# A change to a kernel

A Trainium2 kernel in raw Bass. Each change is traced through the code before it is run; then its result is given, and at the end why.

## The inputs

From the reference program:

~~~python
kernel_name = 'mk_flamingo_gated_d1_seqx_r8_9343a5'
~~~

The reference program's inputs, by name, type and shape:

~~~text
x: float32 [8, 128, 512]
ctx_4096: float32 [8, 128, 512]
mask_BxSxS2_ff1: float32 [8, 128, 128]
g_xattn: float32 [1]
g_ffn: float32 [1]
L0_xattn_wq: float32 [512, 4096]
L0_xattn_wk: float32 [512, 1024]
L0_xattn_wv: float32 [512, 1024]
L0_xattn_wo: float32 [4096, 512]
L0_ffn_W_gate: float32 [1376, 512]
L0_ffn_W_up: float32 [1376, 512]
L0_ffn_W_down: float32 [512, 1376]
~~~

## The kernel

This version passes the check below. Parts that the changes do not touch are left out, as marked.

~~~python
from contextlib import ExitStack
import concourse.bass as bass
from concourse import mybir
P = 128
F32 = mybir.dt.float32
F32R = mybir.dt.float32r
ALU = mybir.AluOpType
ACT = mybir.ActivationFunctionType
AX_X = mybir.AxisListType.X
LN_EPS = 1e-5
MASKED = -1e9
NO_BOUND = 3e38
# ... lines 13 to 25 left out
):
    B, S, DM = x.shape
    KC = DM // P
    G = wq.shape[0]
    HPG = wo.shape[2] // DM
    FC = w_ffn.shape[0]
    HALF = B // 2
    ROWS = HALF * S
    UNITS = G * B
    GU = KC * 2 * P
    assert S == P and ROWS == 512 and DM == 512 and HPG * P == 512 and B == 8 and FC % 2 == 1
    with ExitStack() as ctx:
        def sb(name, shape, dt=F32):
            return ctx.enter_context(nc.sbuf_tensor(name, shape, dt))
        def sem(name):
            return ctx.enter_context(nc.semaphore(name))
        xn_hi = sb("xn_hi", [P, 2, KC, ROWS], F32R)
        xn_lo = sb("xn_lo", [P, 2, KC, ROWS], F32R)
        c_hi = sb("c_hi", [P, B * KC * P], F32R)
        c_lo = sb("c_lo", [P, B * KC * P], F32R)
# ... lines 46 to 49 left out
        wo_hi = sb("wo_hi", [P, HPG, DM], F32R)
        wo_lo = sb("wo_lo", [P, HPG, DM], F32R)
# ... lines 52 to 55 left out
        ot_hi = sb("ot_hi", [P, HPG * P], F32R)
        ot_lo = sb("ot_lo", [P, HPG * P], F32R)
        acc = sb("acc", [P, B, DM])
        wq_raw = sb("wq_raw", [P, HPG * KC * P])
        wkv_raw = sb("wkv_raw", [P, KC * 2 * P])
        wo_raw = sb("wo_raw", [P, HPG * DM])
        q_rot = sb("q_rot", [P, 2, HPG, ROWS])
        k_rot = sb("k_rot", [P, B, P])
        k_rows = sb("k_rows", [P, P])
        bound = sb("bound", [P, B, S])
        tables = sb("tables", [P, 4, P])
        cos_q, sin_q, cos_k, sin_k = (tables[:, n, :] for n in range(4))
        idn = sb("idn", [P, P])
        q_swap = sb("q_swap", [P, ROWS])
        q_c = sb("q_c", [P, ROWS])
        q_s = sb("q_s", [P, ROWS])
# ... lines 72 to 78 stand in the diff
        stats = sb("stats", [P, B, 6])
        meanvar = sb("meanvar", [P, B, 2])
        vareps = sb("vareps", [P, B])
        rstd = sb("rstd", [P, B])
        minus_half = sb("minus_half", [P, B])
        gate_in = sb("gate_in", [P, 2])
        gate_tanh = sb("gate_tanh", [P, 2])
        bank = [ctx.enter_context(nc.psum_tensor(f"bank{n}", [P, 512], F32)) for n in range(8)]
        ps_q = [bank[0], bank[1]]
# ... lines 88 to 96 stand in the diff
        fw_hi = [c_hi[:, n * FW:(n + 1) * FW] for n in range(2)]
        fw_lo = [c_lo[:, n * FW:(n + 1) * FW] for n in range(2)]
        silu = [q_c, q_s]
        hid = [prob[:, n, :, :].rearrange("p h k -> p (h k)") for n in range(2)]
        hid_hi = [pt_hi, ot_hi]
        hid_lo = [pt_lo, ot_lo]
        consts_in = sem("consts_in")
        x_in = [sem(f"x_in{b}") for b in range(B)]
# ... lines 105 to 113 stand in the diff
        ln_stats, ln_aggr, ln_var, ln_rstd, ln_rows = (sem(n) for n in ("ln_stats", "ln_aggr", "ln_var", "ln_rstd", "ln_rows"))
        half_ok = sem("half_ok")
        xt_done, xn_hi_ok, xn_lo_ok = sem("xt_done"), sem("xn_hi_ok"), sem("xn_lo_ok")
        bound_cmp, bound_ok, tanh_ok = sem("bound_cmp"), sem("bound_ok"), sem("tanh_ok")
        q_done, q_swap_ok, q_cos_ok, q_sin_ok, q_rot_ok = (
            sem(n) for n in ("q_done", "q_swap_ok", "q_cos_ok", "q_sin_ok", "q_rot_ok"))
        kv_done, k_cos_ok, k_sin_ok, k_rows_ok, kt_done, k_rot_ok = (
            sem(n) for n in ("kv_done", "k_cos_ok", "k_sin_ok", "k_rows_ok", "kt_done", "k_rot_ok"))
        v_hi_ok, v_lo_ok = sem("v_hi_ok"), sem("v_lo_ok")
        s_done, s_bound_ok, s_max_ok, exp_ok, rinv_ok, prob_ok = (
            sem(n) for n in ("s_done", "s_bound_ok", "s_max_ok", "exp_ok", "rinv_ok", "prob_ok"))
        pt_done, pt_hi_ok, pt_lo_ok = sem("pt_done"), sem("pt_hi_ok"), sem("pt_lo_ok")
# ... lines 126 to 133 stand in the diff
            return ap.bitcast(F32)
        def c_part(t, b):
            return t[:, b * KC * P:(b + 1) * KC * P]
        def xn_part(t, b):
            return t[:, b // HALF, :, (b % HALF) * P:(b % HALF + 1) * P]
        def chunks(ap):
            return ap.rearrange("p (k r) -> p k r", k=KC)
# ... lines 141 to 150 left out
        def mlp_steps(engine, step):
            for half in range(2):
                step(0, half, 0)
                with engine.Fori(0, (FC - 3) // 2) as i:
                    for j in (1, 2):
                        step(i, half, j)
                for f in (FC - 2, FC - 1):
                    step(0, half, f)
        def fw_loads(i, t0):
            return (i + (t0 // 2 + 1)) * 16
        block = ctx.enter_context(nc.Block())
        @block.sync
# ... lines 163 to 180 stand in the diff
            with sp.Fori(0, G - 1) as g:
                sp.wait_ge(wq_hi_ok, g * HPG + HPG)
                sp.wait_ge(wq_lo_ok, g * HPG + HPG)
                sp.dma_start(wq_raw[:, :], wq[g + 1]).then_inc(wq_in, 16)
                sp.wait_ge(wkv_hi_ok, g + 1)
                sp.wait_ge(wkv_lo_ok, g + 1)
                sp.dma_start(wkv_raw[:, :], wkv[g + 1]).then_inc(wkv_in, 16)
# ... lines 188 to 221 stand in the diff
        def _(pe):
            def product(out_ps, lhs, rhs, first=True, last=True):
                (lh, ll), (rh, rl) = lhs, rhs
                pe.matmul(out_ps, lh, rh, start=first, stop=False)
                pe.matmul(out_ps, lh, rl, start=False, stop=False)
# ... lines 227 to 238 stand in the diff
                    mm = product(ps[:, :], (wq_hi[:, head, k, :], wq_lo[:, head, k, :]),
                                 (xn_hi[:, half, k, :], xn_lo[:, half, k, :]), k == 0, k == KC - 1)
                if KC - 1 in parts:
                    mm.then_inc(q_done, 1)
            def project_kv(b):
                for k in range(KC):
                    c = slice((b * KC + k) * P, (b * KC + k + 1) * P)
                    mm = product(ps_kv, (c_hi[:, c], c_lo[:, c]), (wkv_hi[:, k, :], wkv_lo[:, k, :]),
                                 k == 0, k == KC - 1)
                mm.then_inc(kv_done, 1)
            def scores(b):
                for h in range(HPG):
# ... lines 251 to 258 stand in the diff
                    pe.wait_ge(wkv_hi_ok, 1)
                    pe.wait_ge(wkv_lo_ok, 1)
# ... lines 261 to 290 stand in the diff
                for h in range(HPG):
                    mm = pe.transpose(ps_pt[:, h * P:(h + 1) * P], prob[:, b % 2, h, :], idn[:, :])
                mm.then_inc(pt_done, 1)
                if not (last and b == B - 1):
                    nb = (b + 1) % B
                    pe.wait_ge(q_rot_ok, u + (4 * ((b + 1) // 4) + 4))
                    pe.wait_ge(k_rot_ok, u + (b + 2))
                    scores(nb)
                n = b + LEAD_Q
                project = not last or n < B
                if project:
                    if n >= B:
                        pe.wait_ge(wq_hi_ok, g * HPG + (HPG + min(n - B, HPG - 1) + 1))
                        pe.wait_ge(wq_lo_ok, g * HPG + (HPG + min(n - B, HPG - 1) + 1))
# ... lines 305 to 310 stand in the diff
                pe.wait_ge(v_lo_ok, u + (b + 1))
                product(ps_o[:, :], (v_hi[:, b, :], v_lo[:, b, :]), (pt_hi[:, :], pt_lo[:, :])).then_inc(o_done, 1)
# ... lines 313 to 323 stand in the diff
                        pe.wait_ge(wkv_hi_ok, g + 2)
# ... lines 325 to 356 stand in the diff
                first, last = j == 0, j == FC - 1
                if not (half == 1 and last):
                    if last:
                        pe.wait_ge(xn_hi_ok, 2 * B)
                        pe.wait_ge(xn_lo_ok, 2 * B)
# ... lines 362 to 368 stand in the diff
                pe.wait_ge(dn_lo_ok, t + 1)
                if t0 == 0:
                    pe.wait_ge(xn_lo_ok, 2 * B)
                elif first:
                    pe.wait_ge(y_ok, HALF)
                for r in range(HALF):
# ... lines 375 to 381 stand in the diff
            def split_c(b):
                act.wait_ge(c_in[b], 16)
                act.activation(c_part(c_hi, b), q_rot[:, b // HALF, b % HALF, :], ACT.Copy).then_inc(c_hi_ok, 1)
            def split_wq(h, g16):
                act.wait_ge(wq_in, g16)
                act.activation(wq_hi[:, h, :, :].rearrange("p k r -> p (k r)"),
                               wq_raw[:, h * KC * P:(h + 1) * KC * P], ACT.Copy).then_inc(wq_hi_ok, 1)
            def split_wkv(g16):
                act.wait_ge(wkv_in, g16)
# ... lines 391 to 397 stand in the diff
                act.activation(q_swap[0:P // 2, :], ps[P // 2:P, :], ACT.Copy)
                act.activation(q_swap[P // 2:P, :], ps[0:P // 2, :], ACT.Copy).then_inc(q_swap_ok, 1)
            def take_v(b, n):
                act.wait_ge(kv_done, n + 1)
                act.activation(v_hi[:, b, :], ps_kv[:, P:2 * P], ACT.Copy).then_inc(v_hi_ok, 1)
            def take_kt(b, n):
                act.wait_ge(kt_done, n + 1)
                act.activation(k_rot[:, b, :], ps_kt, ACT.Copy).then_inc(k_rot_ok, 1)
            def exponentials(par, n):
                act.wait_ge(s_max_ok, n + 1)
                for h in range(HPG):
# ... lines 409 to 437 stand in the diff
                act.wait_ge(pt_done, u + (b + 1))
                act.activation(pt_hi[:, :], ps_pt[:, :], ACT.Copy).then_inc(pt_hi_ok, 1)
                if b == 0:
# ... lines 441 to 450 stand in the diff
                if not last or b + 3 < B:
                    take_kt((b + 3) % B, u + (b + 3))
                n = b + LEAD_KV
                if not last or n < B:
                    take_v(n % B, u + n)
                if not last:
                    if 1 <= b <= HPG:
# ... lines 458 to 481 stand in the diff
            def sub(out_lo, whole, hi):
                return dve.tensor_tensor(out_lo, whole, f32(hi), ALU.subtract)
            def ln_stat(b, total):
                dve.bn_stats(stats[:, b, :], acc[:, b, :]).then_inc(ln_stats, 1)
                dve.wait_ge(ln_stats, total + 1)
                dve.bn_aggr(meanvar[:, b, :], stats[:, b, :]).then_inc(ln_aggr, 1)
                dve.wait_ge(ln_aggr, total + 1)
# ... lines 489 to 500 stand in the diff
                lo, up = slice(0, P // 2), slice(P // 2, P)
                dve.tensor_tensor(k_s[:, lo], ps_kv[:, up], sin_k[:, lo], ALU.mult)
                dve.tensor_tensor(k_s[:, up], ps_kv[:, lo], sin_k[:, up], ALU.mult).then_inc(k_sin_ok, 1)
                dve.wait_ge(k_cos_ok, n + 1)
                dve.wait_ge(k_sin_ok, n + 1)
                dve.wait_ge(kt_done, n)
                dve.tensor_tensor(k_rows[:, :], k_c[:, :], k_s[:, :], ALU.add).then_inc(k_rows_ok, 1)
            def split_v(b, n):
                sub(v_lo[:, b, :], ps_kv[:, P:2 * P], v_hi[:, b, :]).then_inc(v_lo_ok, 1)
# ... lines 510 to 513 left out
            def rope_q(ps, n):
                dve.wait_ge(q_swap_ok, n + 1)
                dve.wait_ge(q_rot_ok, n)
                dve.tensor_tensor(heads(q_c[:, :]), heads(ps[:, :]), over_heads(cos_q), ALU.mult).then_inc(q_cos_ok, 1)
                dve.tensor_tensor(heads(q_s[:, :]), heads(q_swap[:, :]), over_heads(sin_q), ALU.mult).then_inc(q_sin_ok, 1)
            def row_max(b, par, n):
                dve.wait_ge(s_done, n + 1)
                dve.tensor_tensor(heads(ps_s[:, :]), heads(ps_s[:, :]), over_heads(bound[:, b, :]),
                                  ALU.max).then_inc(s_bound_ok, 1)
                dve.wait_ge(s_bound_ok, n + 1)
                dve.tensor_reduce(nmax[:, par, :], heads(ps_s[:, :]), AX_X, ALU.min).then_inc(s_max_ok, 1)
# ... lines 525 to 558 stand in the diff
                sub(pt_lo[:, :], ps_pt[:, :], pt_hi[:, :]).then_inc(pt_lo_ok, 1)
                more = not (last and b == B - 1)
# ... lines 561 to 574 stand in the diff
                n = b + LEAD_KV
                if not last or n < B:
                    rope_k(u + n)
# ... lines 578 to 589 stand in the diff
            def step(i, half, j):
                t0 = half * FC + j
                t, par = i * 2 + t0, t0 % 2
# ... lines 593 to 606 stand in the diff
        @block.gpsimd
        def _(pool):
            def sub(out_lo, whole, hi):
                return pool.tensor_tensor(out_lo, whole, f32(hi), ALU.subtract)
            def split_c(b):
                pool.wait_ge(c_hi_ok, b + 1)
                sub(c_part(c_lo, b), q_rot[:, b // HALF, b % HALF, :], c_part(c_hi, b)).then_inc(c_lo_ok, 1)
            def ln_power(b, total):
                pool.wait_ge(ln_var, total + 1)
                pool.tensor_tensor(rstd[:, b:b + 1], vareps[:, b:b + 1], minus_half[:, b:b + 1],
                                   ALU.pow).then_inc(ln_rstd, 1)
            def split_wq(h, count):
                pool.wait_ge(wq_hi_ok, count)
                sub(wq_lo[:, h, :, :].rearrange("p k r -> p (k r)"), wq_raw[:, h * KC * P:(h + 1) * KC * P],
                    wq_hi[:, h, :, :].rearrange("p k r -> p (k r)")).then_inc(wq_lo_ok, 1)
            def add_q(half, head, n):
                pool.wait_ge(q_cos_ok, n + 1)
                pool.wait_ge(q_sin_ok, n + 1)
                pool.tensor_tensor(q_rot[:, half, head, :], q_c[:, :], q_s[:, :], ALU.add).then_inc(q_rot_ok, 1)
            def normalise(par, n):
                pool.wait_ge(rinv_ok, n + 1)
                p4 = prob[:, par, :, :]
                pool.tensor_tensor(p4, p4, rinv[:, par, :].unsqueeze(2).broadcast_to([P, HPG, P]),
                                   ALU.mult).then_inc(prob_ok, 1)
# ... lines 631 to 644 stand in the diff
                pool.wait_ge(gu_hi_ok, t + 1)
                sub(fw_lo[par][:, 0:GU], fw_raw[par][:, 0:GU], fw_hi[par][:, 0:GU]).then_inc(gu_lo_ok, 1)
            def slot(g, b, last):
                u = g * B
                if b == 0:
# ... lines 650 to 675 stand in the diff
    ang = np.arange(n_rows, dtype=np.float32)[:, None] * inv_freq[None, :].astype(np.float32)
    cos, sin = np.cos(ang), np.sin(ang)
    cos = np.concatenate([cos, cos], axis=1)
    sin = np.concatenate([-sin, sin], axis=1)
    by = -1.0 / np.sqrt(np.float64(dim))
    return np.stack([cos.T * by, sin.T * by, cos, sin]).astype(np.float32)
def kernel(x, ctx_4096, mask_BxSxS2_ff1, g_xattn, g_ffn, L0_xattn_wq, L0_xattn_wk, L0_xattn_wv, L0_xattn_wo,
# ... lines 683 to 686 left out
    x, c, mask, g_x, g_f, wq, wk, wv, wo, w_gate, w_up, w_down = (
        np.asarray(a) for a in (x, ctx_4096, mask_BxSxS2_ff1, g_xattn, g_ffn, L0_xattn_wq, L0_xattn_wk,
                                L0_xattn_wv, L0_xattn_wo, L0_ffn_W_gate, L0_ffn_W_up, L0_ffn_W_down))
    B, S, DM = x.shape
    KC, G = DM // P, wk.shape[1] // P
    HPG = wq.shape[1] // (G * P)
    F = w_gate.shape[0]
    FC = -(-F // P)
# ... lines 695 to 701 left out
    w_ffn = np.concatenate([chunked(w_gate).reshape(FC, P, KC * P), chunked(w_up).reshape(FC, P, KC * P), down], axis=2)
# ... lines 703 to 723 left out
~~~

## The check

Each version is built for the chip and then run in the instruction-level simulator with its race detector on. The run must end, and the outputs must be finite and agree with the reference within bounds. A version can fail by a data race, a semaphore race, a deadlock, NaN or inf, wrong values, a read of memory that it has not written, or a refusal by the build. The simulator fills memory that was never written with NaN and refuses most reads of bytes that still belong to an earlier tile.

## Change 1, to the kernel above

~~~diff
--- before.py
+++ after.py
@@ -72,7 +72,7 @@
         k_c = sb("k_c", [P, P])
         k_s = sb("k_s", [P, P])
         prob = sb("prob", [P, 2, HPG, P])
-        xn = sb("xn", [P, DM])
+        xn = sb("xn", [P, 2, DM])
         nmax = sb("nmax", [P, 2, HPG])
         rsum = sb("rsum", [P, 2, HPG])
         rinv = sb("rinv", [P, 2, HPG])
@@ -88,9 +88,9 @@
         ps_kv = bank[2][:, 0:2 * P]
         ps_s, ps_pt, ps_o, ps_wo = bank[3], bank[4], bank[5], bank[6]
         ps_kt = bank[7][:, 0:P]
-        ps_x = [bank[6], bank[7]]
-        ps_gate = [bank[0], bank[1]]
-        ps_up = [bank[4], bank[5]]
+        ps_x = [[bank[6], bank[5]], [bank[7], bank[7]]]
+        ps_gate = [bank[0], bank[4]]
+        ps_up = [bank[1], bank[5]]
         ps_y = [bank[2], bank[3], bank[6], bank[7]]
         fw_raw = [wq_raw, wo_raw]
         FW = GU + DM
@@ -105,9 +105,10 @@
         c_in = [sem(f"c_in{b}") for b in range(B)]
         mask_in, gates_in = sem("mask_in"), sem("gates_in")
         wq_in, wkv_in, wo_in = sem("wq_in"), sem("wkv_in"), sem("wo_in")
-        fw_in = [sem("fw_in0"), sem("fw_in1")]
+        gu_in = [sem("gu_in0"), sem("gu_in1")]
+        dn_in = [sem("dn_in0"), sem("dn_in1")]
         out_stored = sem("out_stored")
-        c_hi_ok, c_lo_ok = sem("c_hi_ok"), sem("c_lo_ok")
+        c_hi_ok, c_lo_ok, c_lo_dve_ok = sem("c_hi_ok"), sem("c_lo_ok"), sem("c_lo_dve_ok")
         wq_hi_ok, wq_lo_ok = sem("wq_hi_ok"), sem("wq_lo_ok")
         wkv_hi_ok, wkv_lo_ok = sem("wkv_hi_ok"), sem("wkv_lo_ok")
         wo_hi_ok, wo_lo_ok = sem("wo_hi_ok"), sem("wo_lo_ok")
@@ -126,8 +127,8 @@
         o_done, ot_hi_ok, ot_lo_ok = sem("o_done"), sem("ot_hi_ok"), sem("ot_lo_ok")
         wo_done, acc_ok = sem("wo_done"), sem("acc_ok")
         gu_hi_ok, gu_lo_ok, dn_hi_ok, dn_lo_ok = (sem(n) for n in ("gu_hi_ok", "gu_lo_ok", "dn_hi_ok", "dn_lo_ok"))
-        gate_done, up_done, silu_ok, hid_ok, hid_hi_ok, hid_lo_ok, down_done, y_ok = (
-            sem(n) for n in ("gate_done", "up_done", "silu_ok", "hid_ok", "hid_hi_ok", "hid_lo_ok", "down_done", "y_ok"))
+        gate_done, up_done, silu_ok, hid_ok, hid_hi_ok, hid_lo_ok, y_done, y_ok = (
+            sem(n) for n in ("gate_done", "up_done", "silu_ok", "hid_ok", "hid_hi_ok", "hid_lo_ok", "y_done", "y_ok"))
         LEAD_Q = HALF + 1
         LEAD_KV = HALF
         def f32(ap):
@@ -163,18 +164,21 @@
         def _(sp):
             def load_c(b):
                 sp.dma_start(q_rot[:, b // HALF, b % HALF, :], ctx_t[b].rearrange("p k r -> p (k r)")).then_inc(c_in[b], 16)
+            def load_x(b):
+                sp.dma_start(acc[:, b, :], x[b]).then_inc(x_in[b], 16)
+            for b in range(HALF):
+                load_x(b)
+            sp.dma_start(idn[:, :], ident).then_inc(consts_in, 16)
+            sp.dma_start(wq_raw[:, :], wq[0]).then_inc(wq_in, 16)
             load_c(0)
             sp.dma_start(wkv_raw[:, :], wkv[0]).then_inc(wkv_in, 16)
-            sp.dma_start(acc[:, 0, :], x[0]).then_inc(x_in[0], 16)
-            sp.dma_start(idn[:, :], ident).then_inc(consts_in, 16)
+            load_x(HALF)
             sp.dma_start(tables[:, :, :], rope.rearrange("n p r -> p n r")).then_inc(consts_in, 16)
             for b in range(1, HALF):
                 load_c(b)
-                sp.dma_start(acc[:, b, :], x[b]).then_inc(x_in[b], 16)
-            sp.dma_start(wq_raw[:, :], wq[0]).then_inc(wq_in, 16)
+                load_x(HALF + b)
             sp.dma_start(bound[:, :, :], mask).then_inc(mask_in, 16)
             for b in range(HALF, B):
-                sp.dma_start(acc[:, b, :], x[b]).then_inc(x_in[b], 16)
                 load_c(b)
             sp.dma_start(gate_in[:, :], gates).then_inc(gates_in, 16)
             sp.dma_start(wo_raw[:, :], wo[0]).then_inc(wo_in, 16)
@@ -188,34 +192,39 @@
                 sp.wait_ge(wo_hi_ok, g * HPG + HPG)
                 sp.wait_ge(wo_lo_ok, g * HPG + HPG)
                 sp.dma_start(wo_raw[:, :], wo[g + 1]).then_inc(wo_in, 16)
+            def load_gu(f, par):
+                sp.dma_start(fw_raw[par][:, 0:GU], w_ffn[f][:, 0:GU]).then_inc(gu_in[par], 16)
+            def load_dn(f, par):
+                sp.dma_start(fw_raw[par][:, GU:FW], w_ffn[f][:, GU:FW]).then_inc(dn_in[par], 16)
+            def load_fw(t, f, par):
+                sp.wait_ge(gu_hi_ok, t - 1)
+                sp.wait_ge(gu_lo_ok, t - 1)
+                load_gu(f, par)
+                sp.wait_ge(dn_hi_ok, t - 1)
+                sp.wait_ge(dn_lo_ok, t - 1)
+                load_dn(f, par)
+            def store(half):
+                for b in range(half * HALF, (half + 1) * HALF):
+                    sp.wait_ge(y_ok, b + 1)
+                    sp.dma_start(out[b], acc[:, b, :]).then_inc(out_stored, 16)
             sp.wait_ge(wq_hi_ok, G * HPG)
             sp.wait_ge(wq_lo_ok, G * HPG)
-            sp.dma_start(fw_raw[0][:, 0:FW], w_ffn[0]).then_inc(fw_in[0], 16)
+            load_gu(0, 0)
+            load_dn(0, 0)
             sp.wait_ge(wo_hi_ok, G * HPG)
             sp.wait_ge(wo_lo_ok, G * HPG)
-            sp.dma_start(fw_raw[1][:, 0:FW], w_ffn[1]).then_inc(fw_in[1], 16)
-            def load_fw(t, f, par):
-                sp.wait_ge(dn_hi_ok, t - 1)
-                sp.wait_ge(dn_lo_ok, t - 1)
-                sp.wait_ge(gu_hi_ok, t - 1)
-                sp.wait_ge(gu_lo_ok, t - 1)
-                sp.dma_start(fw_raw[par][:, 0:FW], w_ffn[f]).then_inc(fw_in[par], 16)
-            def store(half):
-                for j in range(HALF):
-                    b = half * HALF + j
-                    sp.wait_ge(y_ok, b + 1)
-                    sp.dma_start(out[b], acc[:, b, :]).then_inc(out_stored, 16)
+            load_gu(1, 1)
+            load_dn(1, 1)
             with sp.Fori(0, (FC - 3) // 2) as i:
-                for j in (0, 1):
-                    load_fw(i * 2 + (2 + j), i * 2 + (2 + j), j)
+                for j in (2, 3):
+                    load_fw(i * 2 + j, i * 2 + j, j % 2)
             load_fw(FC - 1, FC - 1, (FC - 1) % 2)
-            for f in range(2):
+            for f in range(3):
                 load_fw(FC + f, f, (FC + f) % 2)
             store(0)
             with sp.Fori(0, (FC - 3) // 2) as i:
-                for j in (0, 1):
-                    load_fw(i * 2 + (FC + 2 + j), i * 2 + (2 + j), (FC + j) % 2)
-            load_fw(2 * FC - 1, FC - 1, (2 * FC - 1) % 2)
+                for j in (3, 4):
+                    load_fw(i * 2 + (FC + j), i * 2 + j, (FC + j) % 2)
             store(1)
             sp.wait_ge(out_stored, 16 * B)
         @block.tensor
@@ -227,12 +236,14 @@
                 return pe.matmul(out_ps, ll, rh, start=False, stop=last)
             def transpose_xn(b, total):
                 pe.wait_ge(ln_rows, total + 1)
-                if total > 0:
+                if total < B:
+                    if total > 1:
+                        pe.wait_ge(xn_lo_ok, total - 1)
+                else:
                     pe.wait_ge(xn_lo_ok, total)
-                if total >= B:
                     pe.wait_ge(k_rot_ok, UNITS - B + min(b + 5, B))
                 for k in range(KC):
-                    mm = pe.transpose(ps_x[total // B][:, k * P:(k + 1) * P], xn[:, k * P:(k + 1) * P], idn[:, :])
+                    mm = pe.transpose(ps_x[total // B][b % 2][:, k * P:(k + 1) * P], xn[:, b % 2, k * P:(k + 1) * P], idn[:, :])
                 mm.then_inc(xt_done, 1)
             def project_q(n, head, half, ps, parts):
                 for k in parts:
@@ -251,8 +262,22 @@
                     q = q_rot[:, b // HALF, h, (b % HALF) * P:(b % HALF + 1) * P]
                     mm = pe.matmul(ps_s[:, h * P:(h + 1) * P], q, k_rot[:, b, :], start=True, stop=True)
                 mm.then_inc(s_done, 1)
-            pe.wait_ge(consts_in, 32)
-            for n in range(LEAD_KV):
+            def transpose_k(n):
+                pe.wait_ge(k_rows_ok, n + 1)
+                if not (isinstance(n, int) and n == 0):
+                    pe.wait_ge(k_rot_ok, n)
+                pe.transpose(ps_kt, k_rows[:, :], idn[:, :]).then_inc(kt_done, 1)
+            pe.wait_ge(consts_in, 16)
+            for b in range(HALF):
+                transpose_xn(b, b)
+            pe.wait_ge(xn_hi_ok, HALF)
+            pe.wait_ge(xn_lo_ok, HALF)
+            for n in range(HPG):
+                pe.wait_ge(wq_hi_ok, n + 1)
+                pe.wait_ge(wq_lo_ok, n + 1)
+                if n >= 2:
+                    pe.wait_ge(q_cos_ok, n - 1)
+                project_q(n, n, 0, ps_q[n % 2], range(KC))
                 pe.wait_ge(c_hi_ok, n + 1)
                 pe.wait_ge(c_lo_ok, n + 1)
                 if n == 0:
@@ -261,30 +286,44 @@
                 else:
                     pe.wait_ge(v_lo_ok, n)
                 project_kv(n)
-                transpose_xn(n, n)
                 if n > 0:
-                    pe.wait_ge(k_rows_ok, n)
-                    if n > 1:
-                        pe.wait_ge(k_rot_ok, n - 1)
-                    pe.transpose(ps_kt, k_rows[:, :], idn[:, :]).then_inc(kt_done, 1)
-            pe.wait_ge(xn_hi_ok, HALF)
-            pe.wait_ge(xn_lo_ok, HALF)
-            for n in range(HPG):
-                pe.wait_ge(wq_hi_ok, n + 1)
-                pe.wait_ge(wq_lo_ok, n + 1)
-                if n >= 2:
-                    pe.wait_ge(q_cos_ok, n - 1)
-                project_q(n, n, 0, ps_q[n % 2], range(KC))
-                transpose_xn(HALF + n, HALF + n)
+                    transpose_k(n - 1)
+                    transpose_xn(HALF + n - 1, HALF + n - 1)
+            transpose_xn(B - 1, B - 1)
             pe.wait_ge(q_rot_ok, HPG)
             pe.wait_ge(k_rot_ok, 1)
             scores(0)
             pe.wait_ge(xn_hi_ok, B)
             pe.wait_ge(xn_lo_ok, B)
-            pe.wait_ge(c_hi_ok, B)
-            pe.wait_ge(c_lo_ok, B)
             pe.wait_ge(q_cos_ok, HPG - 1)
             project_q(HPG, 0, 1, ps_q[HPG % 2], range(KC))
+            pe.wait_ge(c_hi_ok, B)
+            pe.wait_ge(c_lo_ok, B - 2)
+            pe.wait_ge(c_lo_dve_ok, 2)
+            def project_out(g, b):
+                n = g * B + (b + 1)
+                pe.wait_ge(ot_hi_ok, n)
+                pe.wait_ge(ot_lo_ok, n)
+                for h in range(HPG):
+                    if b == 0:
+                        pe.wait_ge(wo_hi_ok, g * HPG + (h + 1))
+                        pe.wait_ge(wo_lo_ok, g * HPG + (h + 1))
+                    c = slice(h * P, (h + 1) * P)
+                    mm = product(ps_wo[:, :], (ot_hi[:, c], ot_lo[:, c]), (wo_hi[:, h, :], wo_lo[:, h, :]),
+                                 h == 0, h == HPG - 1)
+                mm.then_inc(wo_done, 1)
+            def gate_or_up(which, ps, done, t, half, par):
+                pe.wait_ge(gu_hi_ok, t + 1)
+                pe.wait_ge(gu_lo_ok, t + 1)
+                for k in range(KC):
+                    c = slice((which * KC + k) * P, (which * KC + k + 1) * P)
+                    mm = product(ps[:, :], (fw_hi[par][:, c], fw_lo[par][:, c]),
+                                 (xn_hi[:, half, k, :], xn_lo[:, half, k, :]), k == 0, k == KC - 1)
+                mm.then_inc(done, 1)
+            def gate(t, half, par):
+                gate_or_up(0, ps_gate[par], gate_done, t, half, par)
+            def up(t, half, par):
+                gate_or_up(1, ps_up[par], up_done, t, half, par)
             def slot(g, b, last):
                 u = g * B
                 pe.wait_ge(prob_ok, u + (b + 1))
@@ -305,6 +344,11 @@
                     pe.wait_ge(q_cos_ok, u + (n - 1))
                     where = (n, n % HPG, (n // HPG) % 2, ps_q[n % 2])
                     project_q(*where, range(0, KC // 2))
+                if last and b > 0:
+                    if b > 1:
+                        transpose_xn(b - 2, B + b - 2)
+                        pe.wait_ge(acc_ok, u + (b - 1))
+                    project_out(g, b - 1)
                 pe.wait_ge(pt_hi_ok, u + (b + 1))
                 pe.wait_ge(pt_lo_ok, u + (b + 1))
                 pe.wait_ge(v_hi_ok, u + (b + 1))
@@ -313,11 +357,9 @@
                 if project:
                     project_q(*where, range(KC // 2, KC))
                 if not last or b + 3 < B:
-                    pe.wait_ge(k_rows_ok, u + (b + 4))
-                    pe.wait_ge(k_rot_ok, u + (b + 3))
                     if last and b > 1:
                         pe.wait_ge(xn_lo_ok, B + b - 1)
-                    pe.transpose(ps_kt, k_rows[:, :], idn[:, :]).then_inc(kt_done, 1)
+                    transpose_k(u + (b + 3))
                 n = b + LEAD_KV
                 if not last or n < B:
                     if n >= B:
@@ -325,32 +367,18 @@
                         pe.wait_ge(wkv_lo_ok, g + 2)
                     pe.wait_ge(v_lo_ok, u + n)
                     project_kv(n % B)
-                if last and b > 0:
-                    transpose_xn(b - 1, B + b - 1)
-                pe.wait_ge(ot_hi_ok, u + (b + 1))
-                pe.wait_ge(ot_lo_ok, u + (b + 1))
-                for h in range(HPG):
-                    if b == 0:
-                        pe.wait_ge(wo_hi_ok, g * HPG + (h + 1))
-                        pe.wait_ge(wo_lo_ok, g * HPG + (h + 1))
-                    c = slice(h * P, (h + 1) * P)
-                    mm = product(ps_wo[:, :], (ot_hi[:, c], ot_lo[:, c]), (wo_hi[:, h, :], wo_lo[:, h, :]),
-                                 h == 0, h == HPG - 1)
-                mm.then_inc(wo_done, 1)
+                if not last:
+                    project_out(g, b)
+                elif b == B - 2:
+                    pe.wait_ge(xn_hi_ok, B + HALF)
+                    pe.wait_ge(xn_lo_ok, B + HALF)
+                    gate(0, 0, 0)
+                elif b == B - 1:
+                    up(0, 0, 0)
             attention_slots(pe, slot)
-            def gate_up(t, half, par):
-                pe.wait_ge(gu_hi_ok, t + 1)
-                pe.wait_ge(gu_lo_ok, t + 1)
-                for which, ps, done in ((0, ps_gate[par], gate_done), (1, ps_up[par], up_done)):
-                    for k in range(KC):
-                        c = slice((which * KC + k) * P, (which * KC + k + 1) * P)
-                        mm = product(ps[:, :], (fw_hi[par][:, c], fw_lo[par][:, c]),
-                                     (xn_hi[:, half, k, :], xn_lo[:, half, k, :]), k == 0, k == KC - 1)
-                    mm.then_inc(done, 1)
-            pe.wait_ge(xn_hi_ok, B + HALF)
-            pe.wait_ge(xn_lo_ok, B + HALF)
-            gate_up(0, 0, 0)
-            transpose_xn(B - 1, 2 * B - 1)
+            transpose_xn(B - 2, 2 * B - 2)
+            pe.wait_ge(acc_ok, UNITS - 1)
+            project_out(G - 1, B - 1)
             def step(i, half, j):
                 t0 = half * FC + j
                 t, par = i * 2 + t0, t0 % 2
@@ -362,7 +390,10 @@
                     if t0 > 0:
                         pe.wait_ge(silu_ok, t)
                         pe.wait_ge(hid_ok, t)
-                    gate_up(t + 1, 1 if last else half, 1 - par)
+                    gate(t + 1, 1 if last else half, 1 - par)
+                    up(t + 1, 1 if last else half, 1 - par)
+                    if t0 == 0:
+                        transpose_xn(B - 1, 2 * B - 1)
                 pe.wait_ge(hid_hi_ok, t + 1)
                 pe.wait_ge(hid_lo_ok, t + 1)
                 pe.wait_ge(dn_hi_ok, t + 1)
@@ -375,7 +406,8 @@
                     c = slice(r * P, (r + 1) * P)
                     mm = product(ps_y[r][:, :], (hid_hi[par][:, c], hid_lo[par][:, c]),
                                  (fw_hi[par][:, GU:FW], fw_lo[par][:, GU:FW]), first, last)
-                mm.then_inc(down_done, 1)
+                    if last:
+                        mm.then_inc(y_done, 1)
             mlp_steps(pe, step)
         @block.scalar
         def _(act):
@@ -391,7 +423,7 @@
                 act.activation(wkv_hi[:, :, :].rearrange("p k r -> p (k r)"), wkv_raw[:, :], ACT.Copy).then_inc(wkv_hi_ok, 1)
             def split_xn(b, total):
                 act.wait_ge(xt_done, total + 1)
-                act.activation(xn_part(xn_hi, b), chunks(ps_x[total // B][:, :]), ACT.Copy).then_inc(xn_hi_ok, 1)
+                act.activation(xn_part(xn_hi, b), chunks(ps_x[total // B][b % 2][:, :]), ACT.Copy).then_inc(xn_hi_ok, 1)
             def swap_q(ps, nq):
                 act.wait_ge(q_done, nq + 1)
                 act.wait_ge(q_sin_ok, nq)
@@ -409,29 +441,31 @@
                     e = act.activation(prob[:, par, h, :], ps_s[:, h * P:(h + 1) * P], ACT.Exp,
                                        bias=nmax[:, par, h:h + 1], scale=-1.0, accum_out=rsum[:, par, h:h + 1])
                 e.then_inc(exp_ok, 1)
+            for b in range(HALF):
+                split_xn(b, b)
+            for h in range(HPG):
+                split_wq(h, 16)
             split_c(0)
             split_wkv(16)
-            take_v(0, 0)
-            for b in range(1, HALF):
-                split_c(b)
-                split_xn(b - 1, b - 1)
-                take_v(b, b)
-                if b > 1:
-                    take_kt(b - 2, b - 2)
-            split_xn(HALF - 1, HALF - 1)
-            take_kt(HALF - 2, HALF - 2)
-            for h in range(HPG):
-                split_wq(h, 16)
-            for b in range(HALF, B):
-                split_c(b)
-                swap_q(ps_q[b % 2], b - HALF)
-                split_xn(b, b)
+            for n in range(HPG):
+                swap_q(ps_q[n % 2], n)
+                take_v(n, n)
+                if n > 0:
+                    take_kt(n - 1, n - 1)
+                    split_xn(HALF + n - 1, HALF + n - 1)
+                if n + 1 < HALF:
+                    split_c(n + 1)
+                else:
+                    split_xn(B - 1, B - 1)
+                if n >= 1:
+                    split_c(HALF + n - 1)
+            split_c(B - 1)
             act.wait_ge(gates_in, 16)
             act.activation(gate_tanh[:, :], gate_in[:, :], ACT.Tanh).then_inc(tanh_ok, 1)
             exponentials(0, 0)
             swap_q(ps_q[HPG % 2], HPG)
             def split_gu(par, loaded):
-                act.wait_ge(fw_in[par], loaded)
+                act.wait_ge(gu_in[par], loaded)
                 act.activation(fw_hi[par][:, 0:GU], fw_raw[par][:, 0:GU], ACT.Copy).then_inc(gu_hi_ok, 1)
             def slot(g, b, last):
                 u = g * B
@@ -441,10 +475,15 @@
                     act.wait_ge(wo_in, g * 16 + 16)
                     for h in range(HPG):
                         act.activation(wo_hi[:, h, :], wo_raw[:, h * DM:(h + 1) * DM], ACT.Copy).then_inc(wo_hi_ok, 1)
-                if not (last and b == B - 1):
-                    exponentials((b + 1) % 2, u + (b + 1))
+                if last:
+                    if b > 1:
+                        split_xn(b - 2, B + b - 2)
+                    if b < B - 1:
+                        exponentials((b + 1) % 2, u + (b + 1))
                 act.wait_ge(o_done, u + (b + 1))
                 act.activation(ot_hi[:, :], ps_o[:, :], ACT.Copy).then_inc(ot_hi_ok, 1)
+                if not last:
+                    exponentials((b + 1) % 2, u + (b + 1))
                 n = b + LEAD_Q
                 if not last or n < B:
                     swap_q(ps_q[n % 2], u + n)
@@ -458,24 +497,23 @@
                         split_wq(b - 1, g * 16 + 32)
                     if b == HALF - 1:
                         split_wkv(g * 16 + 32)
-                else:
-                    if b > 0:
-                        split_xn(b - 1, B + b - 1)
-                    if b == HALF:
-                        split_gu(0, 16)
+                elif b in (HALF, HALF + 1):
+                    split_gu(b - HALF, 16)
             attention_slots(act, slot)
+            split_xn(B - 2, 2 * B - 2)
             def step(i, half, j):
                 t0 = half * FC + j
                 t, par = i * 2 + t0, t0 % 2
                 act.wait_ge(gate_done, t + 1)
                 act.activation(silu[par][:, :], ps_gate[par][:, :], ACT.Silu).then_inc(silu_ok, 1)
-                if t0 == 0:
-                    split_xn(B - 1, 2 * B - 1)
-                if t0 != 2 * FC - 1:
-                    split_gu(1 - par, fw_loads(i, t0 + 1))
+                act.wait_ge(dn_in[par], fw_loads(i, t0))
                 act.activation(fw_hi[par][:, GU:FW], fw_raw[par][:, GU:FW], ACT.Copy).then_inc(dn_hi_ok, 1)
                 act.wait_ge(hid_ok, t + 1)
                 act.activation(hid_hi[par][:, :], hid[par], ACT.Copy).then_inc(hid_hi_ok, 1)
+                if t0 == 0:
+                    split_xn(B - 1, 2 * B - 1)
+                if t0 < 2 * FC - 2:
+                    split_gu(par, fw_loads(i, t0 + 2))
             mlp_steps(act, step)
         @block.vector
         def _(dve):
@@ -489,12 +527,13 @@
                 dve.tensor_scalar(vareps[:, b:b + 1], meanvar[:, b, 1:2], LN_EPS, None, ALU.add).then_inc(ln_var, 1)
             def ln_row(b, total):
                 dve.wait_ge(ln_rstd, total + 1)
-                dve.wait_ge(xt_done, total)
-                dve.tensor_scalar(xn[:, :], acc[:, b, :], meanvar[:, b, 0:1], rstd[:, b:b + 1],
+                if total > 1:
+                    dve.wait_ge(xt_done, total - 1)
+                dve.tensor_scalar(xn[:, b % 2, :], acc[:, b, :], meanvar[:, b, 0:1], rstd[:, b:b + 1],
                                   ALU.subtract, ALU.mult).then_inc(ln_rows, 1)
             def split_xn(b, total):
                 dve.wait_ge(xn_hi_ok, total + 1)
-                sub(xn_part(xn_lo, b), chunks(ps_x[total // B][:, :]), xn_part(xn_hi, b)).then_inc(xn_lo_ok, 1)
+                sub(xn_part(xn_lo, b), chunks(ps_x[total // B][b % 2][:, :]), xn_part(xn_hi, b)).then_inc(xn_lo_ok, 1)
             def rope_k(n):
                 dve.wait_ge(v_hi_ok, n + 1)
                 dve.tensor_tensor(k_c[:, :], ps_kv[:, 0:P], cos_k, ALU.mult).then_inc(k_cos_ok, 1)
@@ -525,34 +564,51 @@
             def invert_sums(par, n):
                 dve.wait_ge(exp_ok, n + 1)
                 dve.reciprocal(rinv[:, par, :], rsum[:, par, :]).then_inc(rinv_ok, 1)
-            dve.wait_ge(x_in[0], 16)
-            ln_stat(0, 0)
+            def split_c(b):
+                dve.wait_ge(c_hi_ok, b + 1)
+                sub(c_part(c_lo, b), q_rot[:, b // HALF, b % HALF, :], c_part(c_hi, b)).then_inc(c_lo_dve_ok, 1)
+            def ln_first(b):
+                dve.wait_ge(x_in[b], 16)
+                ln_stat(b, b)
+            ln_first(0)
+            for b in range(1, HALF):
+                ln_first(b)
+                ln_row(b - 1, b - 1)
+                if b > 1:
+                    split_xn(b - 2, b - 2)
+            ln_row(HALF - 1, HALF - 1)
+            split_xn(HALF - 2, HALF - 2)
+            split_xn(HALF - 1, HALF - 1)
+            ln_first(HALF)
             split_wkv(1)
-            ln_row(0, 0)
+            ln_row(HALF, HALF)
             dve.wait_ge(consts_in, 32)
-            for b in range(HALF):
-                rope_k(b)
-                split_v(b, b)
-                split_xn(b, b)
-                dve.wait_ge(x_in[b + 1], 16)
-                ln_stat(b + 1, b + 1)
-                ln_row(b + 1, b + 1)
-            for b in range(HALF, B):
-                rope_q(ps_q[b % 2], b - HALF)
-                split_xn(b, b)
-                if b + 1 < B:
-                    dve.wait_ge(x_in[b + 1], 16)
-                    ln_stat(b + 1, b + 1)
-                    ln_row(b + 1, b + 1)
-            dve.wait_ge(mask_in, 16)
-            dve.tensor_scalar(bound[:, :, :], bound[:, :, :], 0.0, None, ALU.not_equal).then_inc(bound_cmp, 1)
-            dve.wait_ge(bound_cmp, 1)
-            dve.tensor_scalar(bound[:, :, :], bound[:, :, :], -NO_BOUND, -MASKED, ALU.mult, ALU.add).then_inc(bound_ok, 1)
+            for n in range(HPG):
+                rope_q(ps_q[n % 2], n)
+                rope_k(n)
+                split_v(n, n)
+                if n > 0:
+                    split_xn(HALF + n - 1, HALF + n - 1)
+                if HALF + n + 1 < B:
+                    ln_first(HALF + n + 1)
+                    ln_row(HALF + n + 1, HALF + n + 1)
+                if n == 2:
+                    dve.wait_ge(mask_in, 16)
+                    dve.tensor_scalar(bound[:, :, :], bound[:, :, :], 0.0, None, ALU.not_equal).then_inc(bound_cmp, 1)
+                    dve.wait_ge(bound_cmp, 1)
+                    dve.tensor_scalar(bound[:, :, :], bound[:, :, :], -NO_BOUND, -MASKED, ALU.mult, ALU.add).then_inc(bound_ok, 1)
+            split_xn(B - 1, B - 1)
             dve.wait_ge(bound_ok, 1)
-            dve.wait_ge(tanh_ok, 1)
             row_max(0, 0, 0)
+            split_c(HALF)
+            split_c(HALF + 1)
             invert_sums(0, 0)
             rope_q(ps_q[HPG % 2], HPG)
+            dve.wait_ge(tanh_ok, 1)
+            def add_out(b, n):
+                dve.wait_ge(wo_done, n + 1)
+                dve.scalar_tensor_tensor(out=acc[:, b, :], in0=ps_wo[:, :], scalar=gate_tanh[:, 0:1],
+                                         in1=acc[:, b, :], op0=ALU.mult, op1=ALU.add).then_inc(acc_ok, 1)
             def slot(g, b, last):
                 u = g * B
                 dve.wait_ge(pt_hi_ok, u + (b + 1))
@@ -561,14 +617,19 @@
                 if more:
                     row_max((b + 1) % B, (b + 1) % 2, u + (b + 1))
                 if last and b > 0:
+                    if b > 1:
+                        split_xn(b - 2, B + b - 2)
+                    add_out(b - 1, u + (b - 1))
+                    if more:
+                        invert_sums((b + 1) % 2, u + (b + 1))
+                dve.wait_ge(ot_hi_ok, u + (b + 1))
+                sub(ot_lo[:, :], ps_o[:, :], ot_hi[:, :]).then_inc(ot_lo_ok, 1)
+                if last and b > 0:
                     dve.wait_ge(acc_ok, u + b)
                     ln_stat(b - 1, B + b - 1)
-                dve.wait_ge(ot_hi_ok, u + (b + 1))
-                sub(ot_lo[:, :], ps_o[:, :], ot_hi[:, :]).then_inc(ot_lo_ok, 1)
-                if more:
+                    ln_row(b - 1, B + b - 1)
+                else:
                     invert_sums((b + 1) % 2, u + (b + 1))
-                if last and b > 0:
-                    ln_row(b - 1, B + b - 1)
                 n = b + LEAD_Q
                 if not last or n < B:
                     rope_q(ps_q[n % 2], u + n)
@@ -578,12 +639,11 @@
                     split_v(n % B, u + n)
                 if not last and b == HALF - 1:
                     split_wkv(g + 2)
-                if last and b > 0:
-                    split_xn(b - 1, B + b - 1)
-                dve.wait_ge(wo_done, u + (b + 1))
-                dve.scalar_tensor_tensor(out=acc[:, b, :], in0=ps_wo[:, :], scalar=gate_tanh[:, 0:1],
-                                         in1=acc[:, b, :], op0=ALU.mult, op1=ALU.add).then_inc(acc_ok, 1)
+                if not last:
+                    add_out(b, u + b)
             attention_slots(dve, slot)
+            split_xn(B - 2, 2 * B - 2)
+            add_out(B - 1, UNITS - 1)
             dve.wait_ge(acc_ok, UNITS)
             ln_stat(B - 1, 2 * B - 1)
             ln_row(B - 1, 2 * B - 1)
@@ -593,14 +653,14 @@
                 dve.wait_ge(silu_ok, t + 1)
                 dve.wait_ge(up_done, t + 1)
                 dve.tensor_tensor(hid[par], ps_up[par][:, :], silu[par][:, :], ALU.mult).then_inc(hid_ok, 1)
+                dve.wait_ge(hid_hi_ok, t + 1)
+                sub(hid_lo[par][:, :], hid[par], hid_hi[par][:, :]).then_inc(hid_lo_ok, 1)
                 if t0 == 0:
                     split_xn(B - 1, 2 * B - 1)
-                dve.wait_ge(hid_hi_ok, t + 1)
-                sub(hid_lo[par][:, :], hid[par], hid_hi[par][:, :]).then_inc(hid_lo_ok, 1)
                 if j == FC - 1:
-                    dve.wait_ge(down_done, t + 1)
                     for r in range(HALF):
                         b = half * HALF + r
+                        dve.wait_ge(y_done, b + 1)
                         dve.scalar_tensor_tensor(out=acc[:, b, :], in0=ps_y[r][:, :], scalar=gate_tanh[:, 1:2],
                                                  in1=acc[:, b, :], op0=ALU.mult, op1=ALU.add).then_inc(y_ok, 1)
             mlp_steps(dve, step)
@@ -631,14 +691,19 @@
             pool.memset(minus_half[:, :], -0.5).then_inc(half_ok, 1)
             pool.wait_ge(half_ok, 1)
             for b in range(HALF):
-                split_c(b)
                 ln_power(b, b)
-            for h in range(HPG):
+            split_wq(0, 1)
+            ln_power(HALF, HALF)
+            for h in range(1, HPG):
                 split_wq(h, h + 1)
-            for b in range(HALF, B):
-                ln_power(b, b)
-                add_q(0, b - HALF, b - HALF)
-                split_c(b)
+            split_c(0)
+            for n in range(HPG):
+                add_q(0, n, n)
+                if n + 1 < HALF:
+                    ln_power(HALF + n + 1, HALF + n + 1)
+                    split_c(n + 1)
+            split_c(B - 2)
+            split_c(B - 1)
             normalise(0, 0)
             add_q(1, 0, HPG)
             def split_gu(t, par):
@@ -650,26 +715,26 @@
                     for h in range(HPG):
                         pool.wait_ge(wo_hi_ok, g * HPG + (h + 1))
                         sub(wo_lo[:, h, :], wo_raw[:, h * DM:(h + 1) * DM], wo_hi[:, h, :]).then_inc(wo_lo_ok, 1)
+                if not (last and b == B - 1):
+                    normalise((b + 1) % 2, u + (b + 1))
                 if last and b > 0:
                     ln_power(b - 1, B + b - 1)
-                if not (last and b == B - 1):
-                    normalise((b + 1) % 2, u + (b + 1))
                 n = b + LEAD_Q
                 if not last or n < B:
                     add_q((n // HPG) % 2, n % HPG, u + n)
                 if not last and 1 <= b <= HPG:
                     split_wq(b - 1, g * HPG + (HPG + b))
-                if last and b == HALF:
-                    split_gu(0, 0)
+                if last and b in (HALF, HALF + 1):
+                    split_gu(b - HALF, b - HALF)
             attention_slots(pool, slot)
             ln_power(B - 1, 2 * B - 1)
             def step(i, half, j):
                 t0 = half * FC + j
                 t, par = i * 2 + t0, t0 % 2
-                if t0 != 2 * FC - 1:
-                    split_gu(t + 1, 1 - par)
                 pool.wait_ge(dn_hi_ok, t + 1)
                 sub(fw_lo[par][:, GU:FW], fw_raw[par][:, GU:FW], fw_hi[par][:, GU:FW]).then_inc(dn_lo_ok, 1)
+                if t0 < 2 * FC - 2:
+                    split_gu(t + 2, par)
             mlp_steps(pool, step)
 def rope_tables(n_rows, dim, np):
     inv_freq = 1.0 / np.float32(10000.0) ** (np.arange(0, dim, 2, dtype=np.float32) / np.float32(dim))
~~~

### Trace

1. The diff, in order.
   - `xn` grows to `[P, 2, DM]`, which adds 2 KiB per partition.
   - `ps_x` becomes banks 6/5 for the first pass and 7/7 for the second. `ps_gate` is banks 0/4 and `ps_up` is banks 1/5.
   - `fw_in` splits into `gu_in` and `dn_in`. `c_lo_dve_ok` is new, and `down_done` becomes `y_done`.
   - SP: x loads come first, then `idn`, `wq`, c0, `wkv`, x4, `tables`. The FFN loads split into gate/up and down parts.
   - PE: the first wait becomes `consts_in` 16. The prologue is reordered, `project_out` lags one slot in the last group, and gate 0 and up 0 move into the slots.
   - ACT: the prologue is reordered and the `split_c` calls are interleaved.
   - DVE: it takes `split_c(4)` and `split_c(5)`, and `ln_row` alternates halves of `xn`.
   - Pool: the prologue is reordered and `split_gu` runs two chunks ahead.

2. Space. The named tensors come to about 198 KiB: xn_hi/lo 32, c_hi/lo 32, weight splits about 40, v/pt/ot about 16, acc 16, raw 20, q_rot 16, the rest about 26. The Trainium skill gives about 208 KiB usable. Some allocations are left out (46 to 49, 52 to 55), so the figure is approximate; growth is 2 KiB.

3. Double-buffered `xn`. Does row 2 overwrite row 0 too early? `ln_row(2)` waits `xt_done` >= 1, which is transpose 0. PE transpose 2 into bank 6 waits `xn_lo_ok` >= 1, and `split_xn(0)` on DVE itself waited on ACT's read. Transpose 3 into bank 5 waits for 2. Both buffers are covered by these counts.

4. Prologue progress. ACT runs `split_xn(0..3)`, four `split_wq`, `split_c(0)`, `split_wkv`. Pool runs `ln_power(0..3)`, `split_wq(0,1)`, `ln_power(4)`. DVE's `ln_first(4)` follows `split_xn(3)`, and ACT needs nothing from Pool up to `split_wkv`. At n=0, PE's q and kv products feed `swap_q(0)` and `take_v(0)`; at n=1, `transpose_k(0)` needs `k_rows_ok` 1 from DVE's trip 0. No cycle shows.

5. Constants. SP issues `sp.dma_start(idn[:, :], ident).then_inc(consts_in, 16)` and, four transfers later, `sp.dma_start(tables[:, :, :], ...).then_inc(consts_in, 16)`. No wait stands between them, so both can be in flight. PE now has `pe.wait_ge(consts_in, 16)`; it was 32, the sum of both. Can 16 be reached without `idn` having landed?

6. The Trainium skill's DMA page says up to 16 engines finish independently, each posting its own +1, and that two in-flight DMAs sharing one semaphore can satisfy a wait before the first has landed. Completion is not FIFO per issuing engine. Increments from `tables` can therefore contribute to the 16. The next PE work, `transpose_xn(0, 0)`, reads `idn`. Its other wait, `ln_rows` 1, traces back to `x_in[0]` and Pool's `minus_half`, not to `idn`. DVE's later `dve.wait_ge(consts_in, 32)` does not help PE. The wait at 16 can be met by different increments, on every run.

7. The other load semaphores. `load_fw(t)` issues the gate/up part after `gu_hi_ok` and `gu_lo_ok` >= t-1, so chunk t-2 of the same parity was consumed and its `gu_in[par]` increment is in the past. `dn_in[par]` is likewise gated by `dn_hi_ok` and `dn_lo_ok`. `out_stored` is waited only at its total, 16*B. These are sound, unlike `consts_in`.

8. Order of `c_hi_ok`. Run ACT's loop: before it b=0; n=0 gives 1; n=1 gives 2 and then `split_c(HALF + 0)`, which is 4; n=2 gives 3 and 5; n=3 gives 6; then 7. The order is 0, 1, 2, 4, 3, 5, 6, 7, so the fourth increment is for b=4.

9. Pool at n=2 runs `split_c(3)`, waiting `c_hi_ok` >= 4, which only proves part 4. Does something else order part 3? Before it, Pool's `ln_power(7)` needs `ln_var` 8, from DVE after `split_xn(5)`, which waits `xn_hi_ok` 6. ACT issues `split_c(3)` only after that `split_xn(5)`. So nothing orders ACT's write of `c_hi` part 3 before Pool's read. PE at n=3 has the same weak `c_hi_ok` 4. This is a data race, though it occurs well into the prologue. DVE's 4 and 5, at counts 5 and 6, are covered, as are Pool's 6 and 7.

10. FFN banks. Gate 1 overwrites bank 4 (`ps_pt`) and up 1 bank 5 (`ps_o`). DVE's last reads there post `pt_lo_ok` and `ot_lo_ok`, both waited by PE before the last PV product and `project_out`. Gate 0 in bank 0 at slot 6 follows the query projections, which end at slot 2; slot 3's score wait needs all eight `q_rot_ok`. Transpose 15 into bank 7 precedes `ps_y[3]`, guarded by `xn_lo_ok` 2*B.

11. Weighing. Two faults remain. The `consts_in` wait at 16 is PE's first instruction, with two unordered DMAs incrementing that semaphore; `c_hi` part 3 is met only on Pool's third trip. The first to be met should be the semaphore race. If the check treats the two SP transfers as completing in order, the data race on `c_hi` would be reported instead. A pass is very unlikely.

Verdict before the run: it fails with a semaphore race (chance of passing: 4 in 100).

### Result

The version failed with a semaphore race.

~~~text
SemaphoreRace: PE (I-245) waits for semaphore $100 consts_in >= 16, which can be met by SP (I-56) (incremented it to 16) and also by SP (I-61) (incremented it to 32): on hardware the wait may pass after either.
~~~

## Trying a fix

Steps 5 and 6 found it: I-245 is PE's `pe.wait_ge(consts_in, 16)`, I-56 the `idn` load, I-61 the `tables` load. `idn` needs its own semaphore. Steps 8 and 9's `c_hi` race needs ACT to split parts in index order, which cures Pool and PE together.

~~~diff
--- before.py
+++ after.py
@@ -101,5 +101,5 @@
         hid_hi = [pt_hi, ot_hi]
         hid_lo = [pt_lo, ot_lo]
-        consts_in = sem("consts_in")
+        consts_in, idn_in = sem("consts_in"), sem("idn_in")
         x_in = [sem(f"x_in{b}") for b in range(B)]
         c_in = [sem(f"c_in{b}") for b in range(B)]
@@ -169,5 +169,5 @@
             for b in range(HALF):
                 load_x(b)
-            sp.dma_start(idn[:, :], ident).then_inc(consts_in, 16)
+            sp.dma_start(idn[:, :], ident).then_inc(idn_in, 16)
             sp.dma_start(wq_raw[:, :], wq[0]).then_inc(wq_in, 16)
             load_c(0)
@@ -268,5 +268,5 @@
                     pe.wait_ge(k_rot_ok, n)
                 pe.transpose(ps_kt, k_rows[:, :], idn[:, :]).then_inc(kt_done, 1)
-            pe.wait_ge(consts_in, 16)
+            pe.wait_ge(idn_in, 16)
             for b in range(HALF):
                 transpose_xn(b, b)
@@ -458,6 +458,7 @@
                 else:
                     split_xn(B - 1, B - 1)
-                if n >= 1:
-                    split_c(HALF + n - 1)
+                if n >= 2:
+                    split_c(HALF + n - 2)
+            split_c(B - 2)
             split_c(B - 1)
             act.wait_ge(gates_in, 16)
@@ -583,5 +584,5 @@
             split_wkv(1)
             ln_row(HALF, HALF)
-            dve.wait_ge(consts_in, 32)
+            dve.wait_ge(consts_in, 16)
             for n in range(HPG):
                 rope_q(ps_q[n % 2], n)
~~~

Each constant load now has one semaphore, waited on at its full 16, so no other transfer can satisfy either wait. ACT splits parts 0 to 7 in order, so every `c_hi_ok` count of b + 1 proves part b, and DVE's counts 5 and 6 still hold. The moved splits wait only on their own loads, so no cycle appears. The risk is another race hidden behind the first in this long reordering, perhaps in the last group's slots. Chance of passing: 82 in 100.

The patched version failed with a data race.

~~~text
RaceCondition: Single-core race (core 0)
WRITE(q_rot) without proper synchronization with prior op READ(q_rot) which is Pool instruction #16, but this WRITE is only synchronized with Pool instructions through #12.
Prior Instruction I-3201 :  PL TensorTensor wait:S[c_hi_ok]>=1 out=[dt.float32r@c_lo_set:[[4096, 128], [1, 512]]] in=[dt.float32@q_rot_set:[[4096, 128], [1, 512]], dt.float32@c_hi_set:[[4096, 128], [1, 512]]] op=AluOpType.subtract  update:S[c_lo_ok]++1
Current Instruction I-3204 :  PL TensorTensor wait:S[q_sin_ok]>=1 out=[dt.float32@q_rot_set:[[4096, 128], [1, 512]]] in=[dt.float32@q_c_set:[[512, 128], [1, 512]], dt.float32@q_s_set:[[512, 128], [1, 512]]] op=AluOpType.add  update:S[q_rot_ok]++1
~~~

### A second try, on top of the first

The run shows the semaphore race gone; a race that it hid now shows. I-3201 is Pool's `split_c(0)`, which reads raw context part 0 in `q_rot`; I-3204 is Pool's `add_q(0, 0, 0)`, which overwrites it. The write waits for `q_cos_ok` and `q_sin_ok`, which trace back to PE's first query product. The change issues that product before `project_kv(0)` and its `c_lo_ok` wait, so nothing proves the read finished: the write is synchronized with Pool only through #12, the read is #16. Program order on Pool is not accepted for this. Parts 1 to 3 have the same gap, as query product n comes before the wait for part n. Pool must wait for `c_lo_ok` n + 1 before each of those four writes.

~~~diff
--- before.py
+++ after.py
@@ -700,4 +700,5 @@
             split_c(0)
             for n in range(HPG):
+                pool.wait_ge(c_lo_ok, n + 1)
                 add_q(0, n, n)
                 if n + 1 < HALF:
~~~

Pool splits parts 0, 1, 2, 3 in that order, so count n + 1 proves part n was read; the waited instruction always stands earlier on Pool, so no deadlock arises. ACT's read is covered by `c_hi_ok`. For half 1, parts 4 and 5 are ordered through DVE's `q_cos_ok`, and 6 and 7 through PE's `c_lo_ok` wait at B - 2. The remaining risk is another same-engine overwrite in the reordered later slots. Chance of passing: 84 in 100.

The patched version passed the check.

The run confirms that the check meets no further fault, though not on a chip. Neither the `split_c` reorder nor any other hunk of the first try was run alone. The added wait cures what the check reported but may be more order than a chip needs: each Pool core overwrites only partitions that it read itself. "Pool must wait" is too strong: a `c_lo_ok` wait on PE before query product n would order it too. The first try's "needs" is too strong in both places: PE's old wait for 32 would also prove `idn`, and in the old split order a `c_hi_ok` count of 5 on Pool and PE would prove part 3.

## Why change 1 failed

The rule is on the Trainium skill's DMA page: a transfer's engines finish independently, each adding 1, so two transfers in flight on one semaphore can reach 16 before a chosen one has landed. The earlier 32 was their sum, so it proved both.

The second fault has another rule: in this check a Pool write over bytes that an earlier Pool instruction read needs a chain of waits back to that read or an explicit drain on Pool between the two. Before the change, PE's `c_lo_ok` waits for the context products preceded its query products and supplied the chain.

By the DMA page a chip would be exposed to the first fault too. If engines ahead post increments for both transfers while another still moves `idn`, `transpose_xn(0, 0)` can read stale identity bytes; the `ln_rows` wait does not depend on `idn`. Not run on a chip.

The trace in hindsight. The forecast before the first run was right, and steps 5 and 6 decided it.

Step 4 is false in "ACT needs nothing from Pool": `split_xn(0)` waits `xt_done`, which follows `ln_rows`, which needs `ln_rstd` from Pool's `ln_power(0)`. No cycle follows, as `ln_power(0..3)` precede Pool's `split_wq`.

Step 5 is false in "four transfers later": `wq`, c0, `wkv` and x4 stand between, so `tables` is fifth.



Step 11 is false in "Two faults remain": the trace never asks when `add_q` may overwrite the raw context in `q_rot`. That race stands on Pool's first trip, ahead of the one on `c_hi`.

Step 9's race on `c_hi` recounts correctly, but no message reports it; the patched version lacks it, since its order is 0 to 7. The first result settles that the checker does not take SP's transfers as completing in order.

To carry over. When a wait is on a semaphore that several DMAs increment, check whether more than one of those DMAs can be in flight at that wait; if so, a count below their sum does not prove that a chosen one of them has landed. When a change reorders work, check again which wait lets each buffer be overwritten.
